# A change to a kernel

A Trainium2 kernel in raw Bass. Each change is traced through the code before it is run; then its result is given, and at the end why.

## The inputs

From the reference program:

~~~python
kernel_name = 'mk_decoder_postln_d2_seqx_r4_0848f8'
~~~

The reference program's inputs, by name, type and shape:

~~~text
x: float32 [4, 512, 256]
ctx_1024: float32 [4, 512, 256]
mask_BxSxS2_ik0: int32 [4, 512, 512]
L0_attn_W_qkv: float32 [256, 3072]
L0_attn_W_out: float32 [1024, 256]
L0_attn_b_out: float32 [256]
L0_xattn_Wq: float32 [256, 256]
L0_xattn_bq: float32 [256]
L0_xattn_Wk: float32 [256, 256]
L0_xattn_bk: float32 [256]
L0_xattn_Wv: float32 [256, 256]
L0_xattn_bv: float32 [256]
L0_xattn_rel_pos_emb: float32 [255, 16]
L0_ffn_gate_w: float32 [8, 256]
L0_ffn_w1: float32 [8, 1024, 256]
L0_ffn_w2: float32 [8, 256, 1024]
L0_ffn_w3: float32 [8, 1024, 256]
L1_attn_norm_w: float32 [4, 256]
L1_attn_W_in: float32 [4, 1024, 256]
L1_attn_conv_w: float32 [4, 512, 4]
L1_attn_conv_b: float32 [4, 512]
L1_attn_W_x: float32 [4, 96, 512]
L1_attn_W_dt: float32 [4, 512, 64]
L1_attn_b_dt: float32 [4, 512]
L1_attn_A_log: float32 [4, 512, 16]
L1_attn_D: float32 [4, 512]
L1_attn_W_out: float32 [4, 256, 512]
L1_xattn_qkv_w: float32 [768, 256]
L1_xattn_qkv_b: float32 [768]
L1_xattn_sa_out_w: float32 [256, 256]
L1_xattn_sa_out_b: float32 [256]
L1_xattn_in_proj_w: float32 [768, 256]
L1_xattn_in_proj_b: float32 [768]
L1_xattn_mha_out_w: float32 [256, 256]
L1_xattn_mha_out_b: float32 [256]
L1_xattn_lin1_w: float32 [1024, 256]
L1_xattn_lin1_b: float32 [1024]
L1_xattn_lin2_w: float32 [256, 1024]
L1_xattn_lin2_b: float32 [256]
L1_xattn_ln1_g: float32 [256]
L1_xattn_ln1_b: float32 [256]
L1_xattn_ln2_g: float32 [256]
L1_xattn_ln2_b: float32 [256]
L1_xattn_ln3_g: float32 [256]
L1_xattn_ln3_b: float32 [256]
L1_ffn_w_gate: float32 [1024, 256]
L1_ffn_w_up: float32 [1024, 256]
L1_ffn_w_down: float32 [256, 1024]
~~~

## The kernel

This version passes the check below. Parts that the changes do not touch are left out, as marked.

~~~python
import math
from contextlib import ExitStack
import concourse.bass as bass
from concourse import mybir
F32 = mybir.dt.float32
BF16 = mybir.dt.bfloat16
I32 = mybir.dt.int32
ALU = mybir.AluOpType
ACT = mybir.ActivationFunctionType
AX = mybir.AxisListType
P = 128
EXPERT = 6144
# ... lines 13 to 28 left out
class Count:
    def __init__(self, n, p, starts=None, order=None):
# ... lines 31 to 33 left out
        at, self.at = 4 * p, {}
        for r, q, g in order or [(r, q, p) for r in range(2) for q in range(2)]:
            for u in range(g, g + size[g]):
                self.at[r, q, u] = at + u - g
            at += size[g]
        assert at == 4 * n
    def one(self, b, u):
        return b * self.p + u
    def __call__(self, b, u):
        return self.one(b, u) if u < self.p else self.at[b.r, b.p, u]
# ... lines 44 to 78 left out
M_CW, M_CB, M_DTB, M_D, M_NW, M_A, M_N = 0, 16, 20, 24, 28, 30, 94
# ... lines 80 to 82 left out
def decoder(nc, d, out):
    B, S, D = d["x"].shape
    T = S // P
    KC = D // P
    NL = 4
    DI = 512
    NS = 16
    F = 1024
    FC = F // P
    NE = 8
    CI = DI // P
    with ExitStack() as ctx:
        def sb(name, shape, dt=F32):
            return ctx.enter_context(nc.sbuf_tensor(name, shape, dt))
        def sem(name):
            return ctx.enter_context(nc.semaphore(name))
        PS = ctx.enter_context(nc.psum_tensor("PS", [P, 8, 512], F32))
        ident = sb("ident", [P, P])
        ones = sb("ones", [P, P])
# ... lines 102 to 105 left out
        mcol = sb("mcol", [P, NL, M_N])
        gateW = sb("gateW", [P, KC, NE])
        wgu = sb("wgu", [P, KC, 2 * F], BF16)
        wdn = sb("wdn", [P, FC, D], BF16)
        wred = sb("wred", [P, 4])
        wmean = sb("wmean", [P, 4])
# ... lines 112 to 166 left out
        AR = sb("AR", [P, ARENA])
        class Arena:
            def __init__(self, at):
                self.at = at
            def __call__(self, shape, dt=F32):
# ... lines 172 to 176 left out
                v = AR[0:shape[0], self.at:self.at + words]
                if dt != F32:
                    v = v.bitcast(dt)
                self.at += words
                assert self.at <= ARENA, self.at
# ... lines 182 to 188 left out
        def wv(at, kc, n):
            return AR[:, at:at + kc * n].rearrange("p (c n) -> p c n", c=kc)
# ... lines 191 to 200 left out
        b_kT_at = ar.at
# ... lines 202 to 204 left out
        assert ar.at <= 33552
# ... lines 206 to 211 left out
        a_V = ar([P, T, F])
# ... lines 213 to 222 left out
        x_T = ar([P, KC, P])
# ... lines 224 to 228 left out
        mWin, mWx, mWdt, dgc = wv(0, KC, 2 * DI), wv(2048, CI, P), AR[0:64, 2560:3072], wv(3072, 16, P)
        ar = Arena(5120)
        m_xi = ar([P, CI, 515])
        m_t = ar([P, CI, 512])
# ... lines 233 to 235 left out
        mWout = ar([P, CI, D])
# ... lines 237 to 243 left out
        m_sz = [ar([P, CI, 512]) for k in range(2)]
        m_xc = ar([P, CI, 512])
        m_dl = [ar([P, CI, 512]) for k in range(2)]
        m_du = [ar([P, CI, 512]) for k in range(2)]
        assert ar.at == 34316
# ... lines 249 to 252 left out
        dgd = ar([P, CI, P])
# ... lines 254 to 257 left out
        assert ar.at <= 15884
# ... lines 259 to 268 left out
        at_probs = ar.at
# ... lines 270 to 272 left out
        at_xt = ar.at
# ... lines 274 to 279 left out
        f_h = e_pT0.rearrange("p a c n -> p (a c n)").rearrange("p (k n) -> p k n", k=4)
        ar = Arena(at_probs + 4096)
        f_hT = ar([P, 4, FC, P], BF16)
        ar = Arena(19980)
        f_q = [ar([P, T, D]) for p in range(2)]
        f_xT = [ar([P, KC, 512], BF16) for p in range(2)]
        f_sg = ar([P, 2, 512])
        c_x = lambda b: first_x[b.p] if b.r == 0 else e_R[b.p]
        ctx_b = lambda b: first_c[b.p] if b.r == 0 else s_kT[b.p].rearrange("p c n -> p (c n)").rearrange("p (t n) -> p t n", t=T)
        ld_const = sem("ld_const")
        ld_x = sem("ld_x")
        ld_msk = sem("ld_msk")
        ld_a = sem("ld_a")
        ld_b = sem("ld_b")
        ld_raw = sem("ld_raw")
        ld_ex = [sem(f"ld_ex{k}") for k in range(3)]
        ld_tok = [sem(f"ld_tok{k}") for k in range(3)]
        st_y = [sem(f"st_y{k}") for k in range(3)]
        st_x1, zeroed, scattered = sem("st_x1"), sem("zeroed"), sem("scattered")
        ld_x1, ld_cb, gathered = sem("ld_x1"), [sem(f"ld_cb{p}") for p in range(2)], [sem(f"gathered{k}") for k in range(4)]
        st_x2, ld_x2, ld_rep = sem("st_x2"), [sem(f"ld_x2{p}") for p in range(2)], sem("ld_rep")
        st_c, ld_c = sem("st_c"), [sem(f"ld_c{k}") for k in range(4)]
        ld_wdt = sem("ld_wdt")
        top_ok, rank_ps, slot_ok, lists, places = (sem("top_ok"), sem("rank_ps"), sem("slot_ok"),
                                            sem("lists"), sem("places"))
        q_rnd, wred_ok = sem("q_rnd"), sem("wred_ok")
        x_tp, x_tv, x_gu, x_si, x_hd, x_o, x_ev = (sem("x_tp"), sem("x_tv"), sem("x_gu"), sem("x_si"),
                                                   sem("x_hd"), sem("x_o"), sem("x_ev"))
        ld_e = sem("ld_e")
        ld_win = sem("ld_win")
        ld_wx = sem("ld_wx")
        ld_wo = sem("ld_wo")
        const_set = sem("const_set")
        act_set = sem("act_set")
        dve_set = sem("dve_set")
        wmean_ps = sem("wmean_ps")
        st_out = [sem(f"st_out{p}") for p in range(2)]
        dve_own = sem("dve_own")
        dve_own_m = sem("dve_own_m")
        dve_own_e = sem("dve_own_e")
        dve_own_x = sem("dve_own_x")
        act_own_x = sem("act_own_x")
        pj_ps, pj_ev = sem("pj_ps"), sem("pj_ev")
        tm_ps, tm_ev = sem("tm_ps"), sem("tm_ev")
        tr_ps, tr_a, tr_v = sem("tr_ps"), sem("tr_a"), sem("tr_v")
        ln_mv, ln_std, ln_out = sem("ln_mv"), sem("ln_std"), sem("ln_out")
        scores, smax, probs_ok = sem("scores"), sem("smax"), sem("probs_ok")
        pt_ps, pt_a, pt_v = sem("pt_ps"), sem("pt_a"), sem("pt_v")
        den_ok, scaled, av, o_sb = sem("den_ok"), sem("scaled"), sem("av"), sem("o_sb")
        pads, bo_ps, bo_ev = sem("pads"), sem("bo_ps"), sem("bo_ev")
        gate_ps, gate_in, gate_e = sem("gate_ps"), sem("gate_in"), sem("gate_e")
        r_init, ln0_ok = sem("r_init"), sem("ln0_ok")
        sh_ps, sh_ev = sem("sh_ps"), sem("sh_ev")
        d_ss, d_rms = sem("d_ss"), sem("d_rms")
        d_dg, d_hn, d_xc, d_sz, d_r0, d_r1, d_bc = (sem("d_dg"), sem("d_hn"), sem("d_xc"), sem("d_sz"),
                                                    sem("d_r0"), sem("d_r1"), sem("d_bc"))
        d_t, d_min, d_w, d_lb, d_lin, d_delta, d_du = (sem("d_t"), sem("d_min"), sem("d_w"), sem("d_lb"), sem("d_lin"),
                                                       sem("d_delta"), sem("d_du"))
        d_bb, d_dA, d_bx, d_scan, d_hc, d_y, d_dd, d_yz = (sem("d_bb"), sem("d_dA"), sem("d_bx"), sem("d_scan"),
                                                             sem("d_hc"), sem("d_y"), sem("d_dd"), sem("d_yz"))
        f_gu, f_sgd, f_hd = sem("f_gu"), sem("f_sgd"), sem("f_hd")
        f_ht, f_hta, f_o, f_acc = sem("f_ht"), sem("f_hta"), sem("f_o"), sem("f_acc")
        passed = sem("passed")
        f_tr, f_trv, f_xv, f_hq = sem("f_tr"), sem("f_trv"), sem("f_xv"), sem("f_hq")
        block = ctx.enter_context(nc.Block())
        ORDER = (1, 2, 3, 0)
        def head(j, q, per):
            return 2 * j + q
        def step_of(i, per):
            return (i // T, i % T) if per == 2 else (2 * (i // 8) + i % 2, i % 8 // 2)
        def part_of(pT, k, q, per):
# ... lines 351 to 357 left out
        wqkv = wv(W_QKV, KC, 3 * F)
# ... lines 359 to 362 left out
        wlin1, wlin2 = wv(W_LIN1, KC, F), wv(W_LIN2, FC, D)
# ... lines 364 to 377 left out
            def link(self, ins):
                self.mark(ins)
                self.wait()
# ... lines 381 to 383 left out
        def _(sp):
            sp.dma_start(rep, d["rep"].rearrange("(o r) n -> o r n", o=1).to_broadcast([P, 12, D])).then_inc(ld_const, 16)
            sp.dma_start(cols[:], d["cols"]).then_inc(ld_const, 16)
            sp.dma_start(mcol[:], d["mcol"].rearrange("l p n -> p l n")).then_inc(ld_const, 16)
# ... lines 388 to 400 left out
            def attention_loads(b, more):
                sp.wait_ge(av, GT.one(b, AT_B // 4))
                sp.dma_start(b_msk, d["mask"][bass.ds(b, 1)].rearrange("o (t p) n -> p (o t) n", p=P)).then_inc(ld_msk, 16)
                if more:
                    sp.wait_ge(tm_ev, TM.one(b, TM_BV))
                    sp.sem_inc(passed, 1)
# ... lines 407 to 510 left out
        def _(pool):
            pool.memset(ident[:], 0.0).then_inc(const_set, 1)
            pool.memset(sel[:], 0.0).then_inc(const_set, 1)
            pool.memset(ones[:], 1.0).then_inc(const_set, 1)
# ... lines 515 to 533 left out
            pool.memset(ln_0[:], LN64).then_inc(pads, 1)
            pool.memset(pl64[:], LN64).then_inc(pads, 1)
            pool.wait_ge(const_set, 15)
            pool.affine_select(out=from80[:], in_=from80[:], compare_op=ALU.is_ge, fill=0.0, base=-80,
                               pattern=[[0, 1]], channel_multiplier=1).then_inc(const_set, 1)
            pool.affine_select(out=from96[:], in_=from96[:], compare_op=ALU.is_ge, fill=0.0, base=-96,
                               pattern=[[0, 1]], channel_multiplier=1).then_inc(const_set, 1)
            pool.affine_select(out=ident[:], in_=ident[:], compare_op=ALU.not_equal, fill=1.0, base=0,
                               pattern=[[-1, P]], channel_multiplier=1).then_inc(const_set, 1)
            pool.affine_select(out=upper[:], in_=upper[:], compare_op=ALU.is_gt, fill=0.0, base=0,
                               pattern=[[1, P]], channel_multiplier=-1).then_inc(const_set, 1)
            for g in range(3):
                pool.wait_ge(const_set, 19 + g)
                pool.affine_select(out=sel[:], in_=sel[:], compare_op=ALU.not_equal, fill=1.0, base=-64 - 16 * g,
                                   pattern=[[-1, NS]], channel_multiplier=1).then_inc(const_set, 1)
            pool.memset(b_V, 0.0).then_inc(pads, 1)
            def scale(b, at, n, probs):
                s0 = AT(b, at)
                for i in range(n):
                    pool.wait_ge(den_ok, s0 + i + 1)
                    pool.tensor_tensor(probs[:, i % 4], probs[:, i % 4],
                                       rden[:, i % 4, :].rearrange("p (q o) -> p q o", o=1).to_broadcast([P, 2, 512]),
                                       ALU.mult).then_inc(scaled, 1)
            rows_xs = d["xs"].rearrange("o p n -> (o p) n")
            rows_ys = d["ys"].rearrange("o p n -> (o p) n")
            pool.wait_ge(zeroed, NE * CAP // 512 * 16)
            with pool.Fori(0, B) as b:
                scale(b, AT_A, 32, probs)
                scale(b, AT_B, 32, probs)
                pool.wait_ge(slot_ok, b + 1)
                pool.sem_inc(passed, 1)
                for t in range(T):
# ... lines 566 to 571 stand in the diff
                    pool.sem_inc(passed, 1)
                    pool.dma_start(tile128(d["ys"], j * 3 + k), x_y[:, k, :]).then_inc(st_y[k], 16)
            for k in range(3):
                pool.wait_ge(st_y[k], NT_MOE // 3 * 16)
            pool.wait_ge(places, 1)
            for b in range(B):
                for t in range(T):
                    for k in range(2):
# ... lines 580 to 594 stand in the diff
                    pool.tensor_tensor(m_r1, m_r0, m_h1, ALU.subtract).then_inc(d_r1, 1)
                else:
                    pool.wait_ge(d_r0, 2 * j + 2)
                    pool.tensor_tensor(m_r2, m_r1, m_h2, ALU.subtract).then_inc(d_r1, 1)
            def series(j, hf):
                pool.wait_ge(d_w, 2 * j + hf + 1)
                pool.tensor_tensor(m_u[hf], m_u[hf], m_du[j % 2][:, 2 * hf:2 * hf + 2, :], ALU.mult)
            def linear(j, hf):
                h2 = slice(2 * hf, 2 * hf + 2)
                pool.wait_ge(d_lb, 2 * j + hf + 1)
                pool.tensor_tensor(m_dl[j % 2][:, h2, :], m_dl[j % 2][:, h2, :], m_t[:, h2, :], ALU.add).then_inc(d_lin, 1)
            def delta(j, hf):
                h2 = slice(2 * hf, 2 * hf + 2)
                pool.wait_ge(d_lin, 2 * j + hf + 1)
                pool.tensor_tensor(m_dl[j % 2][:, h2, :], m_dl[j % 2][:, h2, :], m_u[hf], ALU.add).then_inc(d_delta, 1)
            def delta_x(j, hf):
                h2 = slice(2 * hf, 2 * hf + 2)
                pool.wait_ge(d_delta, 2 * j + hf + 1)
                pool.tensor_tensor(m_du[j % 2][:, h2, :], m_dl[j % 2][:, h2, :], m_xc[:, h2, :], ALU.mult).then_inc(d_du, 1)
            def start_of(i, w):
                j = i + 1
                if i >= 0 and j % B == B - 1 and j // B + 1 < NL and w in CONV_SLOT:
                    if w == CONV_SLOT[0]:
                        pool.wait_ge(sh_ps, turn(i, "cv3") + 1)
                    conv_weights(j // B + 1, CONV_SLOT.index(w))
                if i >= 0 and i % B == B - 1 and w == 18:
                    pool.wait_ge(d_y, N_STEP * i + 2)
                    direct_weights(i // B + 1)
                if w == 13:
                    split(j, 0)
                if w == 14:
                    split(j, 1)
                if w in (20, 24):
                    series(j, w // 24)
                if w in (21, 25):
                    linear(j, w // 25)
                if w in (22, 27):
                    delta(j, w // 27)
                if w in (28, 30):
                    delta_x(j, w // 2 - 14)
            def weighted(W):
                i, w = W // N_STEP, W % N_STEP
                n = w // 2
                pool.wait_ge(d_scan, W + 1)
                if w % 2 == 0:
                    pool.wait_ge(ld_c[n % 4], 16 * (4 * i + n // 4 + 1))
                if W >= 3:
# ... lines 642 to 650 stand in the diff
                for w in range(N_STEP):
                    weighted(N_STEP * i + w)
                    if i + 1 < N_ITEM:
                        start_of(i, w)
            for r in range(B // 2):
                for p in range(2):
                    scale(Two(r, p), AT_E, 16, e_probs)
        @block.scalar
        def _(act):
            act.wait_ge(ld_const, 64)
            act.activation(mcol[:, :, M_A:M_N], mcol[:, :, M_A:M_N], ACT.Exp).then_inc(act_set, 1)
            act.wait_ge(pads, 5)
            act.activation(ln_0[:], ln_0[:], ACT.Exp, scale=-1.0).then_inc(ln0_ok, 1)
            act.wait_ge(ln0_ok, 1)
            act.activation(ln_0[:], ln_0[:], ACT.Ln, bias=1.0).then_inc(ln0_ok, 1)
            act.wait_ge(ln0_ok, 2)
            act.activation(n_ln0[:], ln_0[:], ACT.Copy, scale=-(1.0 + 2.0 ** -21)).then_inc(ln0_ok, 1)
            def tr_ev(u, dst, base):
                act.wait_ge(tr_ps, TR(base, u) + 1)
                act.activation(dst, PS[:, 6, :].rearrange("p (t q) -> p t q", q=P)
                               if len(dst.shape) == 3 else PS[:, 6, :], ACT.Copy).then_inc(tr_a, 1)
            def pj(b, u, dst, func=ACT.Copy, scale=1.0, bias=0.0):
                act.wait_ge(pj_ps, PJ(b, u) + 1)
                act.activation(dst, PS[:, place(PJ, b, u, 4), :], func, bias=bias, scale=scale).then_inc(pj_ev, 1)
            def ln(b, i):
                act.wait_ge(ln_mv, LN(b, i) + 1)
                act.activation(std[:], mv[:, :, 1], ACT.Sqrt, bias=epsc[:, 0:1]).then_inc(ln_std, 1)
            def attend(b, at, n, src, per, probs, pT):
                s0, g0 = AT(b, at), GT(b, at // 4)
                def exps(i):
                    s = s0 + i
                    act.wait_ge(smax, s + 1)
# ... lines 683 to 691 left out
                def copy(k):
# ... lines 693 to 695 left out
                    act.activation(part_of(pT, k, 1, per), PS[:, 5, :].rearrange("p (c q) -> p c q", q=P), ACT.Copy).then_inc(pt_a, 1)
                for i in range(n + LAG):
                    if at == AT_B and i % 2 == 0:
# ... lines 699 to 701 left out
                    if i < n:
                        exps(i)
                    if i >= LAG and at != AT_B:
                        copy(i - LAG)
            def project(b, prior=None):
                for u, dst in ((TR_X, XT), (TR_C, CT)):
                    tr_ev(u, dst[:, 0, :], b)
                    act.activation(dst[:, 1, :], PS[:, 7, :], ACT.Copy).then_inc(tr_v, 1)
                for c in range(8):
                    if c == 2 and prior is not None:
                        gate_exp(prior)
                    pj(b, PJ_A + 2 * c, a_qT[:, c, :], scale=0.125)
                    pj(b, PJ_A + 2 * c + 1, a_kT[:, c, :])
            def gate_exp(b):
                act.wait_ge(gate_in, b + 1)
                act.activation(g_t[4][:], g_t[2][:], ACT.Exp)
                act.activation(g_t[5][:], g_t[3][:], ACT.Exp).then_inc(gate_e, 1)
            def attention(b):
                attend(b, AT_A, 32, lambda i, q: PS[:, 2 * (i % 2) + q, :], 2, probs, pT)
                for c in range(4):
                    pj(b, PJ_BK + c, b_kT[:, c, :], ACT.Identity, bias=cols[:, C_BK + c:C_BK + c + 1])
                ln(b, 0)
                tr_ev(TR_LNA, XT[:, 0, :], b)
                for c in range(4):
                    pj(b, PJ_BQ + c, b_qT[:, c, :], ACT.Identity, 0.25, cols[:, C_BQ + c:C_BQ + c + 1])
                attend(b, AT_B, 32, lambda i, q: b_S[:, i % 2, q, :], 4, probs, pT)
                ln(b, 1)
                tr_ev(TR_LNB, XT[:, 0, :], b)
            project(0)
            with act.Fori(0, B - 1) as b:
                attention(b)
# ... lines 733 to 747 stand in the diff
                    act.sem_inc(passed, 1)
                    act.wait_ge(x_hd, j * 2)
                    act.activation(x_sg[:, hf], PS[:, 2 * hf, :].rearrange("p (c q) -> p c q", q=P), ACT.Silu).then_inc(x_si, 1)
                if not last:
                    token_T(j + 1)
            with act.Fori(0, NT_MOE - 1) as j:
                expert(j, False)
            expert(NT_MOE - 1, True)
            own = Own(act, act_own_x, 0, 0)
            of = {}
            def norm_sum(j):
                b = j % B
                if j < B:
                    act.wait_ge(ln_out, LN(b, 2) * T + T)
                else:
                    act.wait_ge(sh_ev, turn(j - 3, "o3") + 1)
                if j > 0:
                    act.wait_ge(sh_ps, turn(j - 3, "t1") + 1)
                for t in range(T):
                    ins = act.activation(m_hn[:, t, :], R_all[:, b, t, :], ACT.Square, accum_out=ss[:, t:t + 1])
                own.link(ins)
                act.activation(rms[:], ss[:], ACT.Sqrt, bias=epsc[:, 0:1], scale=1.0 / D).then_inc(d_ss, 1)
                act.preload_act_table_set("natural_log_exp_and_others")
            def norm(j):
                b = j % B
                act.wait_ge(d_rms, j + 1)
                for t in range(T):
                    act.activation(m_hn[:, t, :], R_all[:, b, t, :], ACT.Copy, scale=rms[:, t:t + 1]).then_inc(d_hn, 1)
            def taken(i, name):
                act.wait_ge(sh_ps, turn(i, name) + 1)
                return PS[:, 7, :]
            def xi_out(i, c):
                src = taken(i, f"xi{c}")
                act.activation(m_xi[:, c, 3:515], src, ACT.Copy).then_inc(sh_ev, 1)
            def opening(i, w):
# ... lines 783 to 787 left out
                if w in (27, 28):
                    c = w - 27
                    src = taken(i, f"t{c}")
                    at = M_NW + c
                    act.activation(m_hT[:, c, :], src, ACT.Copy, scale=mcol[:, j // B, at:at + 1]).then_inc(sh_ev, 1)
# ... lines 793 to 796 left out
            def start_of(i, w):
# ... lines 798 to 801 left out
                if w in (2, 4, 6, 8):
                    c = w // 2 - 1
                    src = taken(i, f"cv{c}")
                    act.activation(m_xc[:, c, :], src, ACT.Identity, bias=mcol[:, l, M_CB + c:M_CB + c + 1]).then_inc(sh_ev, 1)
                if w == 13:
# ... lines 807 to 809 left out
                    act.activation(m_r0, src, ACT.Copy)
                    act.activation(m_h1, src, ACT.Copy, scale=from80[:, 0:1]).then_inc(d_r0, 1)
                    act.wait_ge(d_r0, 2 * j + 1)
                    act.sem_inc(sh_ev, 1)
                if w == 14:
                    act.wait_ge(d_r1, 2 * j + 1)
                    act.activation(m_h2, m_r1, ACT.Copy, scale=from96[:, 0:1]).then_inc(d_r0, 1)
                if w == 15 and j > 0:
                    act.wait_ge(d_delta, 2 * j)
                if 15 <= w < 19:
                    c = w - 15
                    src = taken(i, f"dt{c}")
                    bias = mcol[:, l, M_DTB + c:M_DTB + c + 1]
                    act.activation(m_t[:, c, :], src, ACT.Abs, bias=bias)
                    act.activation(m_dl[j % 2][:, c, :], src, ACT.Relu, bias=bias).then_inc(sh_ev, 1)
                if w == 15:
                    act.wait_ge(d_r1, 2 * j + 2)
                    act.activation(m_bc[j % 2], m_r2, ACT.Copy).then_inc(d_bc, 1)
# ... lines 828 to 844 left out
                        act.wait_ge(d_min, 2 * j + hf + 1)
                        of[j, hf, 1] = own.mark(act.activation(u2, ts2, ACT.Square, scale=1.0 / math.sqrt(3.0), bias=sq_b[:, 0:1]))
                if w - 1 in Z_SLOT:
                    c = Z_SLOT.index(w - 1)
                    src = taken(i, f"z{c}")
                    act.activation(m_sz[j % 2][:, c, :], src, ACT.Copy).then_inc(sh_ev, 1)
            def silus(i):
                if i + 1 < N_ITEM:
                    act.wait_ge(sh_ev, turn(i, "cv3") + 1)
                    act.activation(m_xc, m_xc, ACT.Silu).then_inc(d_xc, 1)
                if i >= 0:
                    act.wait_ge(sh_ev, turn(i - 1, "z3") + 1)
                    act.activation(m_sz[i % 2], m_sz[i % 2], ACT.Silu).then_inc(d_sz, 1)
                act.preload_act_table_set("natural_log_exp_and_others")
            def decay(W):
                i, w = W // N_STEP, W % N_STEP
                n, hf = w // 2, w % 2
                if w < 2:
                    act.wait_ge(d_delta, 2 * i + hf + 1)
                if W >= 4:
                    act.wait_ge(d_scan, W - 3)
                for c in range(2):
                    cc = 2 * hf + c
                    at = M_A + cc * NS + n
                    ins = act.activation(m_dA[:, W % 4, c, 1:512], m_dl[i % 2][:, cc, 1:512], ACT.Exp,
                                         scale=mcol[:, i // B, at:at + 1])
                ins.then_inc(d_dA, 1)
            act.preload_act_table_set("natural_log_exp_and_others")
            ln(0, 2)
            for w in range(11, N_STEP):
                opening(-2, w)
            for w in range(N_STEP):
# ... lines 877 to 888 stand in the diff
                decay(W)
            for i in range(N_ITEM):
                for w in range(N_STEP):
                    W = N_STEP * i + w
                    if i + 1 < N_ITEM:
                        start_of(i, w)
                    if W + 3 < N_STEP * N_ITEM:
                        decay(W + 3)
                    if w == 8:
                        silus(i)
                    if i + 2 < N_ITEM:
                        opening(i, w)
            def ln_e(b, i):
                act.wait_ge(ln_mv, LN(b, i) + 1)
                act.activation(std_e[b.p][:], mv_e[b.p][:, :, 1], ACT.Sqrt, bias=epsc[:, 0:1]).then_inc(ln_std, 1)
            def hidden(pair, k):
                b, t = pair[k // T], k % T
                for i in range(2):
                    n = (b.r * 8 + k) * 2 + i
                    act.wait_ge(f_gu, n + 1)
                    if n >= 2:
                        act.wait_ge(f_hd, n - 1)
                    act.activation(f_sg[:, i, :], PS[:, 2 * i, :], ACT.Silu, scale=fq[b.p][:, t, 2:3]).then_inc(f_sgd, 1)
            def moved_h(pair, k):
                n = pair[0].r * 8 + k
                act.wait_ge(f_ht, n + 1)
                if n >= 4:
                    act.wait_ge(f_o, n - 3)
                for g in range(2):
                    ins = act.activation(f_hT[:, n % 4, 4 * g:4 * g + 4, :],
                                         PS[:, 4 + g, :].rearrange("p (c q) -> p c q", q=P), ACT.Copy)
                ins.then_inc(f_hta, 1)
# ... lines 921 to 974 left out
        def _(pe):
            pe.wait_ge(const_set, 22)
            pe.wait_ge(dve_set, 1)
            def tr(b, u, src, c0=0, ln=None):
# ... lines 979 to 981 left out
                for t in range(T):
                    if ln is not None:
                        pe.wait_ge(ln_out, LN(b, ln) * T + t + 1)
                    for c in range(KC):
                        ins = pe.transpose(PS[:, 6 + c, t * P:(t + 1) * P], src[:, t, (c0 + c) * P:(c0 + c + 1) * P], ident[:])
# ... lines 987 to 1001 left out
            def attend(b, at, n, qT, kT, V, per, ot, masked, probs, pT, between=None):
                s0, g0, o0 = AT(b, at), GT(b, at // 4), OT(b, ot)
# ... lines 1004 to 1019 left out
                def moved_on(i):
                    k = i - LAG
                    if 0 <= k < n:
# ... lines 1023 to 1026 left out
                        for q in range(2):
                            for c in range(4):
                                ins = pe.transpose(PS[:, 4 + q, c * P:(c + 1) * P],
                                                   probs[:, k % 4, q, c * P:(c + 1) * P], ident[:])
# ... lines 1031 to 1063 left out
            def rank(b):
                pe.wait_ge(top_ok, b + 1)
                pe.matmul(PS[:, 5, 0:T * NE], upper[:], g_t[6][:].rearrange("p t e -> p (t e)"), start=True, stop=True)
                pe.matmul(PS[:, 5, T * NE:2 * T * NE], ones[:], g_t[6][:].rearrange("p t e -> p (t e)"),
                          start=True, stop=True).then_inc(rank_ps, 1)
            def project(b, prior=None):
# ... lines 1070 to 1082 left out
                for t in range(T):
                    for j in range(2):
                        tm(b, TM_AV + 2 * t + j, XT, t, wqkv, n0=2 * F + j * 512, n=512)
            def attention(b):
# ... lines 1087 to 1089 left out
                def keys():
                    for c in range(4):
                        pj(b, PJ_BK + c, wbk, CT, c)
                attend(b, AT_A, 32, a_qT, a_kT, a_V, 2, OT_A, False, probs, pT, keys)
                for t in range(T):
                    tm(b, TM_AO + t, a_oT, t, waout, kc=FC)
                for t in range(T):
                    tm(b, TM_BV + t, CT, t, wbv)
                tr(b, TR_LNA, X, ln=0)
                pe.wait_ge(tr_a, TR.one(b, TR_LNB))
                pe.wait_ge(tr_v, TR.one(b, TR_LNB))
                for c in range(4):
                    pj(b, PJ_BQ + c, wbq, XT, c)
                pe.wait_ge(pj_ev, PJ.one(b, PJ_EK))
                pe.wait_ge(tm_ev, TM.one(b, TM_EV))
                attend(b, AT_B, 32, b_qT, b_kT, b_V, 4, OT_B, True, probs, pT)
                for t in range(T):
                    for m in range(4):
                        ins = pe.transpose(PS[:, t, m * P:(m + 1) * P], b_oT[:, m, t * P:(t + 1) * P], ident[:])
                    ins.then_inc(bo_ps, 1)
                tr(b, TR_LNB, X, ln=1)
                pe.wait_ge(tr_a, TR.one(b, TR_CB))
                pe.wait_ge(tr_v, TR.one(b, TR_CB))
                for t in range(T):
                    for k in range(KC):
                        ins = pe.matmul(PS[:, 4, t * NE:(t + 1) * NE], XT[:, k, t * P:(t + 1) * P], gateW[:, k, :],
                                        start=k == 0, stop=k == KC - 1)
                ins.then_inc(gate_ps, 1)
            project(0)
            with pe.Fori(0, B - 1) as b:
                attention(b)
                project(b + 1, b)
# ... lines 1122 to 1135 stand in the diff
                pe.sem_inc(passed, 1)
                pe.wait_ge(x_tv, j + 1)
                for hf in range(2):
                    for f in range(4):
                        for w, bank in ((xw1[k], 2 * hf), (xw3[k], 2 * hf + 1)):
                            for kc in range(KC):
                                f0 = (4 * hf + f) * P
                                ins = pe.matmul(PS[:, bank, f * P:(f + 1) * P], w[:, kc, f0:f0 + P], x_T[:, kc, :],
                                                start=kc == 0, stop=kc == KC - 1)
                    ins.then_inc(x_gu, 1)
                if not last:
                    token_T(j + 1, jj + (k + 1) // 3, (k + 1) % 3)
                pe.wait_ge(x_ev, j)
                pe.sem_inc(passed, 1)
                for f in range(FC):
                    if f % 4 == 0:
                        pe.wait_ge(x_hd, j * 2 + (f // 4 + 1))
                    ins = pe.matmul(PS[:, 5 + k, 0:D], x_h[:, f, :], xw2[k][:, f, :], start=f == 0, stop=f == FC - 1)
                ins.then_inc(x_o, 1)
            with pe.Fori(0, NT_MOE // 3 - 1) as j:
                for k in range(3):
                    expert(j, k, False)
            for k in range(3):
                expert(NT_MOE // 3 - 1, k, k == 2)
            pe.wait_ge(x_ev, NT_MOE)
            def free(i, name):
                if turn(i, name):
                    pe.wait_ge(sh_ev, turn(i, name))
                return PS[:, 7, :]
            def project_in(c, bank):
                for k in range(KC):
                    ins = pe.matmul(bank, mWin[:, k, c * P:(c + 1) * P], m_hT[:, k, :], start=k == 0, stop=k == KC - 1)
                return ins
            def opening(i, w):
                j = i + 2
                if w in (26, 27):
                    bank = free(i, f"t{w - 26}")
                    for t in range(T):
                        if w == 26:
                            pe.wait_ge(d_hn, j * T + t + 1)
                        ins = pe.transpose(bank[:, t * P:(t + 1) * P], m_hn[:, t, (w - 26) * P:(w - 25) * P], ident[:])
# ... lines 1177 to 1181 left out
            def start_of(i, w):
                j = i + 1
                l = j // B
                if w < 8:
                    c, half = w // 2, w % 2
                    bank = PS[:, 7, :]
                    if half == 0:
                        bank = free(i, f"cv{c}")
                        pe.wait_ge(d_dg, l * CI + c + 1)
                    for k in (2 * half, 2 * half + 1):
                        ins = pe.matmul(bank, dgc[:, 4 * c + k, :], m_xi[:, c, k:k + 512], start=k == 0, stop=k == 3)
                    if half:
                        ins.then_inc(sh_ps, 1)
                if w in (11, 12):
# ... lines 1196 to 1200 left out
                    for c in (2 * w - 22, 2 * w - 21):
                        ins = pe.matmul(bank, mWx[:, c, :], m_xc[:, c, :], start=c == 0, stop=c == CI - 1)
# ... lines 1203 to 1209 left out
                if w in Z_SLOT:
                    c = Z_SLOT.index(w)
                    bank = free(i, f"z{c}")
                    project_in(CI + c, bank).then_inc(sh_ps, 1)
            def end_of(i, w):
                if w in O_SLOT:
# ... lines 1216 to 1220 left out
                    for c in range(CI):
                        ins = pe.matmul(bank[:, 0:D], m_sz[(i - 1) % 2][:, c, t * P:(t + 1) * P], mWout[:, c, :],
                                        start=c == 0, stop=c == CI - 1)
# ... lines 1224 to 1232 left out
            def direct(i, hf):
                pe.wait_ge(d_dd, i // B + 1)
                if i:
                    pe.wait_ge(d_yz, 4 * i - 2 + 2 * hf)
                for c in (2 * hf, 2 * hf + 1):
                    pe.matmul(PS[:, c, :], dgd[:, c, :], m_xc[:, c, :], start=True, stop=False)
            def add_up(W):
# ... lines 1240 to 1242 left out
                for c in range(2):
                    ins = pe.matmul(PS[:, 2 * hf + c, :], ident[:], m_HC[:, W % 3, c, :], start=False, stop=n == NS - 1)
# ... lines 1245 to 1274 left out
            def quantised(pair, p):
                b = pair[p]
                pe.wait_ge(f_tr, b.b + 1)
                for c in range(KC):
                    for t in range(T):
                        ins = pe.transpose(PS[:, 6 + c, t * P:(t + 1) * P], f_q[b.p][:, t, c * P:(c + 1) * P], ident[:])
                ins.then_inc(f_trv, 1)
            def gate_up(pair, k):
# ... lines 1283 to 1285 left out
                for i in range(2):
# ... lines 1287 to 1289 left out
                    for g in range(2):
                        for kc in range(KC):
                            ins = pe.matmul(PS[:, 2 * i + g, :], f_xT[b.p][:, kc, t * P:(t + 1) * P],
                                            wgu[:, kc, g * F + i * 512:g * F + (i + 1) * 512],
                                            start=kc == 0, stop=kc == KC - 1)
                    ins.then_inc(f_gu, 1)
            def down(pair, k):
                n = pair[0].r * 8 + k
                pe.wait_ge(f_hq, n + 1)
                for c in range(FC):
                    ins = pe.transpose(PS[:, 4 + c // 4, (c % 4) * P:(c % 4 + 1) * P],
                                       f_h[:, n % 4, c * P:(c + 1) * P], ident[:])
# ... lines 1302 to 1330 left out
            for r in range(B // 2):
# ... lines 1332 to 1336 left out
                for b in pair:
                    tr(b, TR_LND, e_X[b.p], ln=3)
# ... lines 1339 to 1346 left out
                for b in pair:
                    tr(b, TR_E1, e_R[b.p], ln=4)
# ... lines 1349 to 1359 left out
                for b in pair:
                    tr(b, TR_E2, e_R[b.p], ln=5)
# ... lines 1362 to 1378 left out
        def _(v):
            v.wait_ge(ld_const, 64)
            v.wait_ge(act_set, 1)
            v.tensor_scalar(mcol[:, :, M_A:M_N], mcol[:, :, M_A:M_N], -1.0, None, ALU.mult).then_inc(r_init, 1)
# ... lines 1383 to 1388 left out
            v.sem_inc(dve_set, 1)
            v.wait_ge(dve_set, 1)
            v.wait_ge(const_set, 22)
            def settle():
                v.sem_inc(passed, 1)
# ... lines 1394 to 1401 left out
            def ln(b, i, own, buf, g=None, beta=None):
                for t in range(T):
                    ins = v.bn_stats(bst[:, t, :], buf[:, t, :])
                own.link(ins)
                settle()
                for t in range(T):
                    ins = v.bn_aggr(mv[:, t, :], bst[:, t, :])
                ins.then_inc(ln_mv, 1)
                v.wait_ge(ln_std, LN(b, i) + 1)
                own.link(v.reciprocal(rstd[:], std[:]))
                if g is None:
                    for t in range(T):
                        v.tensor_scalar(buf[:, t, :], buf[:, t, :], mv[:, t, 0:1], rstd[:, t:t + 1],
                                        ALU.subtract, ALU.mult).then_inc(ln_out, 1)
                else:
                    for t in range(T):
                        ins = v.scalar_tensor_tensor(out=buf[:, t, :], in0=buf[:, t, :], scalar=mv[:, t, 0:1],
                                                     in1=rep[:, g, :], op0=ALU.subtract, op1=ALU.mult)
                    own.link(ins)
                    for t in range(T):
                        v.scalar_tensor_tensor(out=buf[:, t, :], in0=buf[:, t, :], scalar=rstd[:, t:t + 1],
                                               in1=rep[:, beta, :], op0=ALU.mult, op1=ALU.add).then_inc(ln_out, 1)
                v.wait_ge(ln_out, LN(b, i) * T + T)
            def attend(b, at, n, own, per, ot, zero_key, out_T, masked, pT):
                s0, g0 = AT(b, at), GT(b, at // 4)
# ... lines 1427 to 1484 left out
            def attention(b):
# ... lines 1486 to 1488 left out
                v.sem_inc(passed, 1)
                v.wait_ge(scattered, b * 2 * T * 16)
                v.sem_inc(passed, 1)
# ... lines 1492 to 1496 left out
                ln(b, 0, own, X)
# ... lines 1498 to 1512 left out
                ln(b, 1, own, X)
# ... lines 1514 to 1579 left out
                                     l_thr[:].rearrange("p (o k) -> p o k", o=1).to_broadcast([P, NE, 16]), ALU.is_gt))
            own.link(v.tensor_reduce(l_n[:], l_cmp[:], AX.X, ALU.add))
            own.link(v.tensor_copy(l_inc[:, 0:1], l_n[:, 0:1]))
            for e in range(1, NE - 1):
                own.link(v.tensor_tensor(l_inc[:, e:e + 1], l_inc[:, e - 1:e], l_n[:, e:e + 1], ALU.add))
            def over_tiles(a):
                return a[:, 0:NE - 1].rearrange("p (o e) -> p o e", o=1).to_broadcast([P, NT_MOE, NE - 1])
            jb = l_j[:].rearrange("p (j o) -> p j o", o=1).to_broadcast([P, NT_MOE, NE - 1])
            own.link(v.tensor_tensor(l_hit[:], jb, over_tiles(l_inc), ALU.is_ge))
            own.link(v.tensor_reduce(l_e[:], l_hit[:], AX.X, ALU.add))
            own.link(v.tensor_tensor(l_hit[:], l_hit[:], over_tiles(l_n), ALU.mult))
            own.link(v.tensor_reduce(l_r[:], l_hit[:], AX.X, ALU.add))
            own.link(v.tensor_tensor(l_r[:], l_j[:], l_r[:], ALU.subtract))
            own.link(v.scalar_tensor_tensor(out=l_r[:], in0=l_e[:], scalar=CAP // P, in1=l_r[:], op0=ALU.mult, op1=ALU.add))
            own.link(v.tensor_scalar(l_r[:], l_r[:], NE * CAP // P - 1.0, None, ALU.min))
            own.link(v.tensor_copy(e_list[:], l_e[:]))
            v.tensor_copy(r_list[:], l_r[:]).then_inc(lists, 1)
            def per_pair(a):
                return a.rearrange("p (o e) -> p o e", o=1).to_broadcast([P, B * 2 * T, NE - 1])
            pairs = s_all[:].rearrange("p b n -> p (b n)")
            own.link(v.tensor_scalar(l_gap[:], l_n[:, 0:NE - 1], float(P), -float(CAP), ALU.mult, ALU.add))
            own.link(v.tensor_tensor(s_hit[:], pairs.rearrange("p (n o) -> p n o", o=1).to_broadcast([P, B * 2 * T, NE - 1]),
                                     per_pair(r_base[:, 1:NE]), ALU.is_ge))
            own.link(v.tensor_tensor(s_hit[:], s_hit[:], per_pair(l_gap[:]), ALU.mult))
            own.link(v.tensor_reduce(s_off[:], s_hit[:], AX.X, ALU.add))
            own.link(v.tensor_tensor(s_off[:], s_off[:], pairs, ALU.add))
            v.tensor_copy(g_idx[:].rearrange("p b n -> p (b n)"), s_off[:]).then_inc(places, 1)
            parts = [(w_raw[:, 0:4096].rearrange("p (c n) -> p c n", c=KC)[:, :, 0:F], KC),
                     (w_raw[:, 0:4096].rearrange("p (c n) -> p c n", c=KC)[:, :, F:2 * F], KC),
                     (w_raw[:, 4096:6144].rearrange("p (c n) -> p c n", c=FC), FC)]
            v.wait_ge(ld_raw, 32)
            for i, (raw, _) in enumerate(parts):
# ... lines 1612 to 1618 stand in the diff
                    ins = v.tensor_scalar(raw[:, c, :], raw[:, c, :], wscale[:, i:i + 1], ROUND, ALU.mult, ALU.add)
            own.link(ins)
            v.tensor_scalar(w_raw, w_raw, ROUND - 1.0, ROUND + 1.0, ALU.max, ALU.min).then_inc(q_rnd, 1)
            own.close()
            def expert(jj, k):
                j = jj * 3 + k
                for hf in range(2):
                    v.wait_ge(x_si, j * 2 + (hf + 1))
                    v.sem_inc(passed, 1)
                    v.tensor_tensor(x_h[:, 4 * hf:4 * hf + 4, :], PS[:, 2 * hf + 1, :].rearrange("p (c q) -> p c q", q=P),
                                    x_sg[:, hf], ALU.mult).then_inc(x_hd, 1)
                v.wait_ge(x_o, j + 1)
                v.sem_inc(passed, 1)
                v.wait_ge(st_y[k], jj * 16)
                v.tensor_copy(x_y[:, k, :], PS[:, 5 + k, 0:D]).then_inc(x_ev, 1)
            with v.Fori(0, NT_MOE // 3) as j:
                for k in range(3):
                    expert(j, k)
            v.wait_ge(dve_set, 2)
            v.wait_ge(st_x1, B * 16)
            v.wait_ge(scattered, B * 2 * T * 16)
            own = Own(v, dve_own_x, 0, 0)
            def inverse(j):
                v.wait_ge(d_ss, j + 1)
                v.reciprocal(rms[:], rms[:]).then_inc(d_rms, 1)
            v.memset(m_xi[:, :, 0:3], 0.0)
            for b in range(B):
                v.wait_ge(ld_x1, B * 16)
                v.wait_ge(gathered[b], 2 * T * 16)
                for k in range(2):
                    for t in range(T):
                        ins = v.scalar_tensor_tensor(out=R_all[:, b, t, :], in0=c_b[b][:, 1 + k, t, :],
# ... lines 1651 to 1654 left out
                ln(b, 2, own, R_all[:, b])
# ... lines 1656 to 1743 left out
            def quantised(b):
# ... lines 1745 to 1748 left out
                v.tensor_scalar(f[:, :, 2], f[:, :, 0], wmean[:, 0:1], None, ALU.mult)
                v.tensor_scalar(f[:, :, 3], f[:, :, 0], wmean[:, 1:2], None, ALU.mult)
# ... lines 1751 to 1758 left out
            def hidden(pair, k):
# ... lines 1760 to 1772 left out
                v.tensor_scalar(f[:, t, 6:7], f[:, t, 4:5], wmean[:, 2:3], None, ALU.mult)
# ... lines 1774 to 1874 left out
def kernel(**a):
# ... lines 1876 to 1897 left out
    M = "L1_attn_"
    def mvec(v, k):
        return v.reshape(4, -1, 128, k).transpose(0, 2, 1, 3).reshape(4, 128, -1)
    mcol = np.concatenate([mvec(g[M + "conv_w"], 4), mvec(g[M + "conv_b"], 1), mvec(g[M + "b_dt"], 1),
                           mvec(g[M + "D"], 1), mvec(g[M + "norm_w"], 1), mvec(g[M + "A_log"], 16)], 2)
    wx = t(M + "W_x")
    arrays = {
        "x": g["x"], "ctx": g["ctx_1024"], "mask": g["mask_BxSxS2_ik0"],
        "rep": rep, "cols": cols, "mcol": mcol,
# ... lines 1907 to 1929 left out
~~~

## The check

Each version is built for the chip and then run in the instruction-level simulator with its race detector on. The run must end, and the outputs must be finite and agree with the reference within bounds. A version can fail by a data race, a semaphore race, a deadlock, NaN or inf, wrong values, a read of memory that it has not written, or a refusal by the build. The simulator fills memory that was never written with NaN and refuses most reads of bytes that still belong to an earlier tile.

## Change 1, to the kernel above

~~~diff
--- before.py
+++ after.py
@@ -566,6 +566,18 @@
                     for k in range(2):
                         pool.indirect_dma_start(rows_xs, bass.IndirectOffsetOnAxis(slots[:, k * T + t:k * T + t + 1], 0),
                                                 X[:, t, :], None).then_inc(scattered, 16)
+            def conv_weights(l, c):
+                for k in range(4):
+                    at = M_CW + 4 * c + k
+                    ins = pool.tensor_scalar(dgc[:, 4 * c + k, :], ident[:], mcol[:, l, at:at + 1], None, ALU.mult)
+                ins.then_inc(d_dg, 1)
+            def direct_weights(l):
+                for c in range(CI):
+                    ins = pool.tensor_scalar(dgd[:, c, :], ident[:], mcol[:, l, M_D + c:M_D + c + 1], None, ALU.mult)
+                ins.then_inc(d_dd, 1)
+            for c in range(CI):
+                conv_weights(0, c)
+            direct_weights(0)
             with pool.Fori(0, NT_MOE // 3) as j:
                 for k in range(3):
                     pool.wait_ge(x_ev, j * 3 + (k + 1))
@@ -580,15 +592,6 @@
                         pool.indirect_dma_start(c_b[b][:, 1 + k, t, :], None, rows_ys,
                                                 bass.IndirectOffsetOnAxis(g_idx[:, b, k * T + t:k * T + t + 1], 0)
                                                 ).then_inc(gathered[b], 16)
-            def conv_weights(l, c):
-                for k in range(4):
-                    at = M_CW + 4 * c + k
-                    ins = pool.tensor_scalar(dgc[:, 4 * c + k, :], ident[:], mcol[:, l, at:at + 1], None, ALU.mult)
-                ins.then_inc(d_dg, 1)
-            def direct_weights(l):
-                for c in range(CI):
-                    ins = pool.tensor_scalar(dgd[:, c, :], ident[:], mcol[:, l, M_D + c:M_D + c + 1], None, ALU.mult)
-                ins.then_inc(d_dd, 1)
             def split(j, k):
                 if k == 0:
                     pool.wait_ge(d_r0, 2 * j + 1)
@@ -642,9 +645,6 @@
                     pool.wait_ge(d_y, W - 2)
                 pool.tensor_tensor(m_HC[:, W % 3], m_H[:, W % 3, :].rearrange("p (c s) -> p c s", c=2),
                                    m_cb[:, n % 4:n % 4 + 1, :].to_broadcast([P, 2, 512]), ALU.mult).then_inc(d_hc, 1)
-            for c in range(CI):
-                conv_weights(0, c)
-            direct_weights(0)
             for w in range(N_STEP):
                 start_of(-1, w)
             for i in range(N_ITEM):
@@ -733,15 +733,15 @@
                 project(b + 1, b)
             attention(B - 1)
             gate_exp(B - 1)
+            def token_T(j):
+                act.wait_ge(x_tp, j + 1)
+                act.activation(x_T, PS[:, 4, 0:KC * P].rearrange("p (c q) -> p c q", q=P), ACT.Copy).then_inc(x_tv, 1)
+            token_T(0)
             act.wait_ge(q_rnd, 1)
             for c in range(KC):
                 act.activation(wgu[:, c, :], w_raw[:, 2 * F * c:2 * F * (c + 1)], ACT.Identity, bias=nround[:, 0:1])
             act.activation(wdn[:], w_raw[:, 4096:6144].rearrange("p (c n) -> p c n", c=FC), ACT.Identity,
                            bias=nround[:, 0:1]).then_inc(dve_set, 1)
-            def token_T(j):
-                act.wait_ge(x_tp, j + 1)
-                act.activation(x_T, PS[:, 4, 0:KC * P].rearrange("p (c q) -> p c q", q=P), ACT.Copy).then_inc(x_tv, 1)
-            token_T(0)
             def expert(j, last):
                 for hf in range(2):
                     act.wait_ge(x_gu, j * 2 + (hf + 1))
@@ -877,12 +877,10 @@
                 start_of(-1, w)
                 if w == 2:
                     ln(1, 2)
-                if w == 6:
-                    ln(2, 2)
-                if w == 7:
-                    ln(3, 2)
                 if w == 8:
                     silus(-1)
+                if w in (9, 10):
+                    ln(w - 7, 2)
                 opening(-1, w)
             act.preload_act_table_set("natural_log_exp_and_others")
             for W in range(3):
@@ -1122,14 +1120,13 @@
             attention(B - 1)
             rank(B - 1)
             pe.wait_ge(wred_ok, 1)
-            pe.matmul(PS[:, 0, 0:3], ones[:], wred[:, 0:3], start=True, stop=True).then_inc(wmean_ps, 1)
+            pe.matmul(PS[:, 4, KC * P:KC * P + 3], ones[:], wred[:, 0:3], start=True, stop=True).then_inc(wmean_ps, 1)
             def token_T(j, jj, k):
                 pe.wait_ge(ld_tok[k], jj * 16 + 16)
                 for c in range(KC):
                     ins = pe.transpose(PS[:, 4, c * P:(c + 1) * P], x_tok[:, k, c * P:(c + 1) * P], ident[:])
                 ins.then_inc(x_tp, 1)
             token_T(0, 0, 0)
-            pe.wait_ge(dve_set, 2)
             def expert(jj, k, last):
                 j = jj * 3 + k
                 pe.wait_ge(ld_ex[k], jj * 16 + 16)
@@ -1612,7 +1609,7 @@
                 ins = v.tensor_reduce(wred[:, i:i + 1], raw, AX.XY, ALU.add, apply_absolute_value=True)
             ins.then_inc(wred_ok, 1)
             v.wait_ge(wmean_ps, 1)
-            own.link(v.tensor_scalar(wmean[:, 0:3], PS[:, 0, 0:3], 1.0 / (F * D), 1e-5, ALU.mult, ALU.max))
+            own.link(v.tensor_scalar(wmean[:, 0:3], PS[:, 4, KC * P:KC * P + 3], 1.0 / (F * D), 1e-5, ALU.mult, ALU.max))
             own.link(v.reciprocal(wscale[:, 0:3], wmean[:, 0:3]))
             for i, (raw, kc) in enumerate(parts):
                 for c in range(kc):
~~~

### Trace

1. Hunks in order.
- Pool: `conv_weights`, `direct_weights` and their first calls move ahead of the expert loop. Buffers `dgc`, `dgd`, `ident`, `mcol`; semaphores `d_dg`, `d_dd`.
- Pool: the old definitions and old calls go.
- ACT: `token_T(0)` moves ahead of `act.wait_ge(q_rnd, 1)` and the `wgu`/`wdn` casts. `x_T`, PSUM bank 4, `x_tp`, `x_tv`.
- ACT: `ln(2, 2)` and `ln(3, 2)` move from w = 6, 7 to w = 9, 10, after `silus(-1)`.
- PE: the `wmean` matmul moves from bank 0, columns 0:3, to bank 4, columns 256:259 (KC*P = 256, as `x_T` and the 0:KC*P slices fit D = 256). `pe.wait_ge(dve_set, 2)` goes.
- DVE: the `wmean` read follows to bank 4, columns 256:259.

2. Pool operands. `ident` is finished before the `const_set` 19 wait of the `sel` loop. The conv and D columns of `mcol` come from DMA; Pool has passed `slot_ok`, which follows DVE's `ld_const` 64. `pool.tensor_scalar` reads and writes SBUF only, legal for GpSimd. The counts are unchanged: four `d_dg` and one `d_dd` for layer 0. Definedness closes.

3. Does the earlier write hit live bytes? `dgc` is `wv(3072, 16, P)`, AR words 3072 to 5120; `dgd` lies above word 34316. The last Pool wait before the writes is now `slot_ok` B, not the last `x_ev`. The placements of `xw1`, `x_tok`, `w_raw`, `x_y` and of the late loads are left out, so overlap with the expert phase cannot be settled. This stays open and carries no verdict.

4. ACT `token_T(0)`. It waits `x_tp` 1 and then writes `x_T`. PE's transpose for it needs `ld_tok[0]` 16 and `wmean_ps` already issued. ACT has finished `gate_exp(B - 1)`. No printed wait of PE on `q_rnd` remains, so no cycle appears here. Whether `x_T` overlaps `w_raw` is left out.

5. ACT's late norms. `silus(-1)` waits for the cv3 evacuation, done by ACT itself at `start_of(-1, 8)`. Then `ln(2, 2)` at w = 9 and `ln(3, 2)` at w = 10 meet `ln_mv` in the same order as before. DVE's statements around 1656 to 1743 are left out, so whether DVE is asked for something between those points cannot be read. No printed line shows a cycle.

6. Removed `dve_set` wait. It kept PE's experts from writing bank 0 before DVE had read `wmean` there, and followed ACT's casts. Bank 0 no longer holds `wmean`. `wgu` and `wdn` are read much later; DVE still has `v.wait_ge(dve_set, 2)` ahead of its later phase, which feeds the PE work. The old purpose closes for bank 0.

7. Is bank 4 guarded as bank 0 was? PE order after the change:
- `pe.matmul(PS[:, 4, KC * P:KC * P + 3], ...).then_inc(wmean_ps, 1)`
- `pe.wait_ge(ld_tok[k], jj * 16 + 16)`, that is `ld_tok[0]` 16
- two transposes into `PS[:, 4, 0:128]` and `PS[:, 4, 128:256]`, then `x_tp` 1.

DVE order: `v.wait_ge(wmean_ps, 1)`, then `tensor_scalar(wmean[:, 0:3], PS[:, 4, KC * P:KC * P + 3], ...)`. Its completion is marked through `own`, which PE does not wait on in the printed lines. So once `wmean_ps` is 1, DVE's read and PE's transposes are both free to start, with only the token DMA between. That DMA's printed prerequisite on DVE is `lists`-like work, which comes before the read; its own issue lines are left out, though nothing printed ties it to `wmean`.

8. Do disjoint columns save it? The bytes are disjoint, 256:259 against 0:256, and the transposes' start flag clears bits, not data. The Trainium skill's PSUM page, however, says that a TensorE write and a VectorE read on one bank and quadrant at once raise `PSUM_COLLISION`, disjoint columns included, and must be guarded by semaphore per bank. All 128 partitions are touched by both. ACT's `token_T(0)` copy from bank 4 after `x_tp` is likewise unordered with DVE's read; two reads on one bank collide too.

9. Later trips: `token_T(1)` is issued after the first expert's gate and up matmuls. It needs no DVE acknowledgement of `wmean` either, until `x_hd`, which follows DVE in program order. The exposed window is therefore the first `token_T`. Under the previous code it wrote bank 4 while `wmean` was in bank 0, and bank 0 had the `dve_set` 2 wait before reuse. The change removed that separation.

10. Weighing. The ranking puts the bank 4 conflict first, met at the first token transpose right after `wmean_ps`. The possible AR overlap of the early diagonals is second and would also be a race; the moved norms are a lesser hang risk. The forecast is a data race, as a PSUM bank conflict between PE's transposes and DVE's `wmean` read. The uncertainty left is the unseen issue lines for `ld_tok`.

Verdict before the run: it fails with a data race (chance of passing: 30 in 100).

### Result

The version failed with a data race.

~~~text
PsumBankConflict: PSUM bank conflict (core 0): PE WRITE(PS) and the earlier DVE READ(PS) both use PSUM bank 4, partitions 0-31, and nothing orders them: the earlier instruction is DVE instruction #1990 and engine PE is only synchronized with DVE instructions through #1989.
Prior Instruction I-21167 : DVE TensorScalarPtr wait:S[wmean_ps]>=1 out=[dt.float32@wmean_set:[[4, 128], [1, 3]]] in=[dt.float32@PS_set+2304:[[4096, 128], [1, 3]], 0.000003814697265625, 0.00001] op0=AluOpType.mult reverse0=False op1=AluOpType.max reverse1=False apply_transpose=False is_tensor_scalar_addr=False is_scalar_tensor_tensor=False is_tensor_tensor_scan=False negate_second_output=False  update:S[dve_own_m]++1
Current Instruction I-11946 :  PE Matmult wait:S[ld_tok0]>=16 out=[dt.float32@PS_set+2048:[[4096, 128], [1, 128]]] in=[dt.float32@ident_set:[[128, 128], [1, 128]], dt.float32@AR_set+40720:[[47116, 128], [1, 128]]] start_tensor_calc=True stop_tensor_calc=True is_transpose=True tile_size=(128, 128) tile_position=(0, 0) 
~~~

## Trying a fix

Step 7 found this fault. PE's transpose into `PS_set+2048` (bank 4) waits only for `ld_tok0` 16 and is synchronized through DVE #1989, while the `wmean` read at `PS_set+2304` (also bank 4) is DVE #1990. The result needs a bank whose next PE write already follows that read.

~~~diff
--- before.py
+++ after.py
@@ -1121,5 +1121,5 @@
             rank(B - 1)
             pe.wait_ge(wred_ok, 1)
-            pe.matmul(PS[:, 4, KC * P:KC * P + 3], ones[:], wred[:, 0:3], start=True, stop=True).then_inc(wmean_ps, 1)
+            pe.matmul(PS[:, 5, 0:3], ones[:], wred[:, 0:3], start=True, stop=True).then_inc(wmean_ps, 1)
             def token_T(j, jj, k):
                 pe.wait_ge(ld_tok[k], jj * 16 + 16)
@@ -1610,5 +1610,5 @@
             ins.then_inc(wred_ok, 1)
             v.wait_ge(wmean_ps, 1)
-            own.link(v.tensor_scalar(wmean[:, 0:3], PS[:, 4, KC * P:KC * P + 3], 1.0 / (F * D), 1e-5, ALU.mult, ALU.max))
+            own.link(v.tensor_scalar(wmean[:, 0:3], PS[:, 5, 0:3], 1.0 / (F * D), 1e-5, ALU.mult, ALU.max))
             own.link(v.reciprocal(wscale[:, 0:3], wmean[:, 0:3]))
             for i, (raw, kc) in enumerate(parts):
~~~

Bank 5 is next written by expert 0's down projection, after `x_hd` 1, which DVE raises after its `wmean` read. The earlier `rank` results there are likely read before DVE raises `wred_ok`, which PE awaits. Counts stay unchanged, and `token_T(0)` keeps its early place. Left-out arena placements could still expose a race from the early `dgc`, `dgd` or `x_T` writes, and the moved norms could still hang, so a pass is likely but not certain. Chance of passing: 76 in 100.

The patched version passed the check.

The run confirms that bank 5 removes the reported conflict, in the simulator; the patched version was not run on a chip. The patch cures the fault by using an order already there: DVE's `x_hd` 1 follows its `wmean` read, and PE waits for it before writing bank 5. It gives up only the result's place in bank 4. That DVE's earlier `rank` reads precede `wred_ok` was a guess at left-out lines.

## Why change 1 failed

The deciding rule is in the message and in the Trainium skill's PSUM page: TensorE writing and VectorE reading one bank and quadrant together raise `PSUM_COLLISION`, disjoint columns included. A chip would be harmed whenever the two overlap in time; the failing version was not run on one.

Before the change `wmean` sat in bank 0, apart from the token transposes, and `pe.wait_ge(dve_set, 2)` came before the experts refilled that bank.

The trace in hindsight. The forecast was right, by the real cause. Steps 7 and 8 decided it.

Step 9 is false in "The exposed window is therefore the first `token_T`": `token_T(1)` is issued before PE's first `x_hd` wait, so on the printed waits it is exposed too.

In step 7 "`lists`-like work" as the token DMA's prerequisite is a guess, since those issue lines are left out. Step 3 is loose in "not the last `x_ev`": before the change Pool's last waits ahead of these writes were `st_y` and then `places` 1, which come after the last `x_ev`. Steps 3 and 5 also rested on left-out lines. The patched version keeps the early diagonals, the early ACT `token_T(0)` and the moved norms, so the feared AR overlap and hang did not appear in the simulator. The ACT read that step 8 also named no longer shares a bank with the `wmean` read there.

To carry over. When a small PSUM result moves to another bank, list the accesses of every engine to that whole bank in the quadrants the result touches, free columns included, both the last ones before the result is written and the next ones after it. Find what orders the result's write after the earlier accesses of other engines, and what orders each later access of an engine other than the reader's after the result's read. When a wait is deleted because the result left its bank, check that the new bank has one in its place.
